# A change to a kernel

A Trainium2 kernel in raw Bass. Each change is traced through the code before it is run; then its result is given, and at the end why.

## The inputs

From the reference program:

~~~python
kernel_name = 'mk_prb_d1_jaxref_r8_80b134'
~~~

The reference program's inputs, by name, type and shape:

~~~text
L0_attn_x: float32 [4, 1024, 128]
L0_attn_wq: float32 [128, 128]
L0_attn_bq: float32 [128]
L0_attn_wk: float32 [128, 128]
L0_attn_bk: float32 [128]
L0_attn_wv: float32 [128, 128]
L0_attn_bv: float32 [128]
L0_attn_wo: float32 [128, 128]
L0_attn_bo: float32 [128]
L0_ffn_norm_scale: float32 [128]
L0_ffn_gate_w: float32 [32, 128]
L0_ffn_gate_b: float32 [32]
L0_ffn_w1: float32 [32, 256, 128]
L0_ffn_b1: float32 [32, 256]
L0_ffn_w2: float32 [32, 128, 128]
L0_ffn_b2: float32 [32, 128]
~~~

## The kernel

This version passes the check below. Parts that the changes do not touch are left out, as marked.

~~~python
from contextlib import ExitStack
import concourse.bass as bass
from concourse import mybir
F32 = mybir.dt.float32
BF16 = mybir.dt.bfloat16
I32 = mybir.dt.int32
U32 = mybir.dt.uint32
ALU = mybir.AluOpType
ACT = mybir.ActivationFunctionType
AX = mybir.AxisListType
P = 128
D = 128
BATCHES = 4
SEQ = 1024
TOKENS = BATCHES * SEQ
TILES = TOKENS // P
BT = SEQ // P
E = 32
K = 4
CAP = TOKENS + P
SLOT_TILES = 160
ROW = D + 2
DEST, WEIGHT = D, D + 1
NOWHERE = 1 << 20
DUMMY = E * CAP
WCOLS = 3 * D + 2
U = 10
SCALE = float(D) ** -0.5
MASKED = -1.0e9
LIMIT, ALPHA = 7.0, 1.702
EPS = 1e-5
SPREAD = K * BT
HALF = SPREAD // 2
ROUTE = 21
DLT, MEMBER, RANKS_READ, COMB = 1, 4, 6, 13
POS_AT = [17, 21]
RANK_STEP = 6
PADS = 8
PLAN = 15
PT_AT = [0, 2, 4, 6, 8, 9, 10, 11, 12]
def layer(nc, x, wqkv, bq, bk, bv, wo, bo, norm_scale, gate_wT, gate_b, experts, b2, out):
    slots = nc.dram_tensor("slots", [DUMMY + P, ROW], F32).ap()
    parts = nc.dram_tensor("parts", [TOKENS * K, D], F32).ap()
    plan_dram = nc.dram_tensor("plan", [2 * P, 2], I32).ap()
    ctx = ExitStack()
    with ctx:
        def sb(name, shape, dt=F32):
            return ctx.enter_context(nc.sbuf_tensor(name, shape, dt))
        def sem(name):
            return ctx.enter_context(nc.semaphore(name))
        xs = sb("xs", [P, TILES, D])
        wqkv_s = sb("wqkv_s", [P, 3, D])
        wo_s = sb("wo_s", [P, D])
        bias_s = sb("bias_s", [P, 3])
        bq_scaled = sb("bq_scaled", [P, 1])
        bv_b = sb("bv_b", [P, D])
        scale_b = sb("scale_b", [P, D])
        gate_b_b = sb("gate_b_b", [P, E])
        gate_raw = sb("gate_raw", [P, E])
        gate_s = sb("gate_s", [P, E])
        b2_s = sb("b2_s", [E + 1, D])
        ident = sb("ident", [P, P])
# ... lines 63 to 76 left out
        stat = sb("stat", [P, 3, TILES])
# ... lines 78 to 81 left out
        st_b = sb("st_b", [P, 3, BT])
        xn = sb("xn", [P, BT, D])
        tt = sb("tt", [P, BT, D])
        xnT = sb("xnT", [P, SEQ])
        qT = sb("qT", [P, SEQ])
        kT = sb("kT", [P, SEQ])
        v = sb("v", [P, BT, D])
# ... lines 89 to 102 left out
        comb = sb("comb", [P, BT, P])
        combT = sb("combT", [E + 1, SEQ])
# ... lines 105 to 128 left out
        wx = sb("wx", [P, U, WCOLS])
        xg = sb("xg", [P, U, ROW])
        xgT = sb("xgT", [P, 2, P])
        hg = sb("hg", [P, 2, P])
        hl = sb("hl", [P, 2, P])
        hl1 = sb("hl1", [P, 2, P])
        sl = sb("sl", [P, 2, P])
        hw = sb("hw", [P, 2, P])
        ye = sb("ye", [P, U, D])
        CH = 4
        LB = 4
# ... lines 140 to 142 left out
        big = ctx.enter_context(nc.psum_tensor("big", [P, 2, 1024], F32))
        mid = ctx.enter_context(nc.psum_tensor("mid", [P, 2, 512], F32))
        o_ps_t = ctx.enter_context(nc.psum_tensor("o_ps_t", [P, 512], F32))
        rt_ps_t = ctx.enter_context(nc.psum_tensor("rt_ps_t", [P, 512], F32))
# ... lines 147 to 149 left out
        const_loaded = sem("const_loaded")
        pool_const = sem("pool_const")
        dve_const = sem("dve_const")
        stats = sem("stats")
        xn_done, t_done, base_done, st_done = sem("xn_done"), sem("t_done"), sem("base_done"), sem("st_done")
        lg_done, top_done, route = sem("lg_done"), sem("top_done"), sem("route")
        v_done, masked, smax, ot_done = sem("v_done"), sem("masked"), sem("smax"), sem("ot_done")
        den_done, acc_done, b2_added = sem("den_done"), sem("acc_done"), sem("b2_added")
        xnT_ps, lg_ps, proj_ps, rank_ps = sem("xnT_ps"), sem("lg_ps"), sem("proj_ps"), sem("rank_ps")
        s_ps, pt_ps, o_ps, pr_ps = sem("s_ps"), sem("pt_ps"), sem("o_ps"), sem("pr_ps")
        ct_ps, b2_ps, cnt_ps = sem("ct_ps"), sem("b2_ps"), sem("cnt_ps")
        xnT_done, qk_done, ex_done, pay_done = sem("xnT_done"), sem("qk_done"), sem("ex_done"), sem("pay_done")
        p_done, pt_done, ct_done = sem("p_done"), sem("pt_done"), sem("ct_done")
# ... lines 163 to 166 left out
        padded = sem("padded")
        tile_in = [sem(f"tile_in{u}") for u in range(U)]
        xg_ps, xg_done, h_ps, g_done = sem("xg_ps"), sem("xg_done"), sem("h_ps"), sem("g_done")
        l_done, sl_done, hw_done = sem("l_done"), sem("sl_done"), sem("hw_done")
        y_ps, y_done = sem("y_ps"), sem("y_done")
        returned = [sem(f"returned{u}") for u in range(U)]
        sum_in = [sem(f"sum_in{b}") for b in range(LB)]
        summed, stored = sem("summed"), sem("stored")
        NCONST = 11
        block = ctx.enter_context(nc.Block())
        def head_start(eng, *sems):
            for s in sems:
                eng.sem_inc(s, 1)
        def upto(eng, s, n):
            if not isinstance(n, int) or n > 0:
                eng.wait_ge(s, n + 1)
        def bcast(ap, shape):
            return ap.broadcast_to(shape)
        @block.sync
        def _(sp):
# ... lines 187 to 191 left out
            sp.dma_start(bias_s[:, 2:3], norm_scale).then_inc(const_loaded, 16)
            sp.dma_start(gate_raw[:], gate_wT).then_inc(const_loaded, 16)
            sp.dma_start(gate_b_b[:], gate_b.partition_broadcast(P)).then_inc(const_loaded, 16)
            sp.dma_start(scale_b[:], norm_scale.rearrange("d a -> (d a)").partition_broadcast(P)).then_inc(const_loaded, 16)
            sp.dma_start(bv_b[:], bv.partition_broadcast(P)).then_inc(const_loaded, 16)
            sp.dma_start(wo_s[:], wo).then_inc(const_loaded, 16)
            sp.dma_start(b2_s[0:E, :], b2).then_inc(const_loaded, 16)
# ... lines 199 to 254 left out
            def const(ins, then=True):
                made[0] += 1
                ins.then_inc(pool_const, 1)
                if then:
                    pool.wait_ge(pool_const, made[0])
# ... lines 260 to 298 left out
        def _(pe):
            pe.wait_ge(const_loaded, 16 * NCONST)
            pe.wait_ge(pool_const, PAD_READY)
            pe.wait_ge(dve_const, DVE_CONST)
            head_start(pe, xnT_ps, lg_ps, proj_ps, rank_ps, s_ps, pt_ps, o_ps, pr_ps, ct_ps, b2_ps, xg_ps, h_ps, y_ps)
            def logits(r):
                upto(pe, pt_done, 12 * r - 12)
                upto(pe, v_done, 2 * r)
                for g in range(2):
                    upto(pe, xn_done, BT * r + 4 * (g + 1))
                    for j in range(4):
                        last = pe.transpose(mid[:, g, P * j:P * j + P], xn[:, 4 * g + j, :], ident[:])
                    last.then_inc(xnT_ps, 1)
                upto(pe, xnT_done, 2 * r + 2)
                upto(pe, acc_done, BT * r - BT)
                for j in range(BT):
                    last = pe.matmul(lg_ps_v[:, j, :], xnT[:, P * j:P * j + P], gate_s[:], start=True, stop=True)
                last.then_inc(lg_ps, 1)
# ... lines 317 to 322 left out
                    pe.matmul(rank_ps_v[:, j + 1:BT, :], ones_bf[:],
                              bcast(member[:, j, :].unsqueeze(1), [P, BT - 1 - j, E]), start=False, stop=False)
                pe.matmul(rank_ps_v, earlier[:], member[:], start=False, stop=True).then_inc(rank_ps, 1)
            def expert_bias(r):
                upto(pe, p_done, BT * r)
                upto(pe, route, ROUTE * r + COMB)
                for j in range(BT):
                    last = pe.transpose(big[:, 0, P * j:P * j + P], comb[:, j, :], ident[:])
                    if j % 4 == 3:
                        last.then_inc(ct_ps, 1)
                upto(pe, ct_done, 2 * r + 2)
                for j in range(BT):
                    last = pe.matmul(big[:, 1, P * j:P * j + P], combT[:, P * j:P * j + P], b2_s[:],
                                     start=True, stop=True)
                last.then_inc(b2_ps, 1)
            def project_in(c):
                upto(pe, ct_done, 2 * c + 2)
                upto(pe, b2_added, c + 1)
                upto(pe, pt_done, 12 * c)
                for g in range(2):
                    for w in range(2):
                        pe.matmul(big[:, g, 512 * w:512 * w + 512], wqkv_s[:, w, :],
                                  xnT[:, 512 * g:512 * g + 512], start=True, stop=True).then_inc(proj_ps, 1)
                    for j in range(4):
                        last = pe.matmul(mid[:, g, P * j:P * j + P], xnT[:, P * (4 * g + j):P * (4 * g + j + 1)],
                                         wqkv_s[:, 2, :], start=True, stop=True)
                    last.then_inc(proj_ps, 1)
            def scores(c, i):
                w = SEQ - P * i
                if i < 2:
                    upto(pe, qk_done, 4 * c + 4)
                else:
                    upto(pe, p_done, BT * c + i - 1)
                for a in range(0, w, 512):
                    n = min(512, w - a)
                    last = pe.matmul(big[:, i % 2, a:a + n], qT[:, P * i:P * i + P],
                                     kT[:, P * i + a:P * i + a + n], start=True, stop=True)
                last.then_inc(s_ps, 1)
            def transpose_probs(c, i, xnT_out):
                upto(pe, p_done, BT * c + i + 1)
                if i == 0:
                    upto(pe, v_done, 2 * c + 2)
                    upto(pe, xnT_done, 2 * c + xnT_out)
                else:
                    upto(pe, pt_done, 12 * c + PT_AT[i])
# ... lines 368 to 389 left out
                    upto(pe, route, rank_read)
                pe.matmul(rt_ps_t[:, 0:D], oT[:, i % 2, :], wo_s[:], start=True, stop=True).then_inc(pr_ps, 1)
            def attend(c, r):
                project_in(c)
                if r is not None:
                    logits(r)
                else:
                    upto(pe, route, ROUTE * BATCHES)
                    upto(pe, acc_done, BT * c)
                    pe.matmul(rt_ps_t[:, 0:E], ones_bf[:], seen[:], start=True, stop=True).then_inc(cnt_ps, 1)
                scores(c, 0)
                scores(c, 1)
                for i in range(BT + 2):
                    if i < BT:
                        transpose_probs(c, i, 2 if r is None else 4)
                    if i + 2 < BT:
                        scores(c, i + 2)
                    if i == RANK_STEP and r is not None:
                        ranks(r, BT * c + i - 2)
                    if 0 <= i - 1 < BT:
                        values(c, i - 1)
                    if 0 <= i - 2 < BT:
                        if i - 2 == 0:
                            if r is not None:
                                upto(pe, lg_done, BT * r + BT)
                            else:
                                pe.wait_ge(planned, 1)
                        project_out(c, i - 2, ROUTE * r + RANKS_READ if i == RANK_STEP and r is not None else None)
                if r is not None:
                    expert_bias(r)
            logits(0)
            ranks(0, None)
            expert_bias(0)
            with pe.Fori(0, BATCHES - 1) as c:
                attend(c, c + 1)
            attend(BATCHES - 1, None)
# ... lines 426 to 430 left out
            def tile_H(it, u):
                n = it * U + u
                upto(pe, xg_done, n + 1)
                upto(pe, l_done, 2 * n - 2 if u >= 1 else it * (2 * U))
                pe.matmul(big[:, u % 2, 512:512 + P], wx[:, u, 0:D], xgT[:, u % 2, :], start=True, stop=True)
                pe.matmul(big[:, u % 2, 512 + P:512 + 2 * P], wx[:, u, D:2 * D], xgT[:, u % 2, :],
                          start=True, stop=True).then_inc(h_ps, 1)
# ... lines 438 to 461 left out
        def _(act):
            act.wait_ge(const_loaded, 16 * NCONST)
            act.wait_ge(dve_const, DVE_CONST)
            head_start(act, xnT_done, qk_done, ex_done, pay_done, p_done, pt_done, ct_done, xg_done, sl_done, y_done)
            def rows_T(r):
                for g in range(2):
                    upto(act, xnT_ps, 2 * r + g + 1)
                    act.copy(xnT[:, 512 * g:512 * g + 512], mid[:, g, :]).then_inc(xnT_done, 1)
            def payload(r, g, free):
                if free is not None:
                    act.wait_ge(pay_free, free)
                for j in range(4 * g, 4 * g + 4):
                    upto(act, t_done, BT * r + j + 1)
                    act.copy(pay[:, K * j:K * j + K, 0:D], bcast(tt[:, j, :].unsqueeze(1), [P, K, D]))\
                       .then_inc(pay_done, 1)
            def top_exp(r):
                upto(act, route, ROUTE * r + DLT)
                act.activation(ex[:], dlt[:], ACT.Exp).then_inc(ex_done, 1)
            def comb_T(r):
                for g in range(2):
                    upto(act, ct_ps, 2 * r + g + 1)
                    act.copy(combT[:, 512 * g:512 * g + 512], big[0:E + 1, 0, 512 * g:512 * g + 512])\
                       .then_inc(ct_done, 1)
            def qk(c, g, w):
                upto(act, proj_ps, 6 * c + 3 * g + w + 1)
                act.activation((qT, kT)[w][:, 512 * g:512 * g + 512], big[:, g, 512 * w:512 * w + 512], ACT.Identity,
                               bias=(bq_scaled[:, 0:1], bias_s[:, 1:2])[w], scale=(SCALE, 1.0)[w]).then_inc(qk_done, 1)
            def exps(c, i):
                upto(act, smax, BT * c + i + 1)
                upto(act, pt_ps, 12 * c + (PT_AT[i - 1] if i >= 2 else 0))
                w = SEQ - P * i
                act.activation(prob[:, i % 2, 0:w], big[:, i % 2, 0:w], ACT.Exp, bias=neg_m[:, i:i + 1],
                               accum_out=rsum[:, i:i + 1]).then_inc(p_done, 1)
# ... lines 495 to 499 left out
                    upto(act, pt_ps, 12 * c + PT_AT[i] + m + 1)
                    act.copy(probT[:, i % 2, 512 * m:512 * m + n], mid[:, m, 0:n]).then_inc(pt_done, 1)
            def attend(c, r):
                for g in range(2):
                    for w in range(2):
                        qk(c, g, w)
                if r is not None:
                    rows_T(r)
                exps(c, 0)
                for i in range(BT):
                    if i + 1 < BT:
                        exps(c, i + 1)
                    if r is not None:
                        if i == 4:
                            top_exp(r)
                        if i == 6:
                            payload(r, 0, 2 * c + 1)
                    probs_T(c, i)
                if r is not None:
                    comb_T(r)
                    payload(r, 1, 2 * c + 2)
            rows_T(0)
            top_exp(0)
            payload(0, 0, None)
            payload(0, 1, None)
            comb_T(0)
            with act.Fori(0, BATCHES - 1) as c:
                attend(c, c + 1)
            attend(BATCHES - 1, None)
            def tile_X(it, u):
                n = it * U + u
                upto(act, xg_ps, n + 1)
                upto(act, h_ps, n - 1 if u >= 1 else it * U)
                act.copy(xgT[:, u % 2, :], big[:, u % 2, 0:P]).then_inc(xg_done, 1)
            def tile_S(it, u):
                n = it * U + u
                upto(act, g_done, n + 1)
# ... lines 537 to 559 left out
        def _(dve):
            n_const = [0]
            def const(ins):
                n_const[0] += 1
                ins.then_inc(dve_const, 1)
# ... lines 565 to 570 left out
            const(dve.memset(comb[:], 0.0))
            dve.wait_ge(dve_const, n_const[0])
            const(dve.memset(comb[:, :, E:E + 1], 1.0))
            dve.wait_ge(const_loaded, 16 * NCONST)
            const(dve.tensor_scalar(bq_scaled[:], bias_s[:, 0:1], SCALE, None, ALU.mult))
            const(dve.tensor_scalar(gate_s[:], gate_raw[:], bias_s[:, 2:3], None, ALU.mult))
            assert n_const[0] == DVE_CONST
            n_stat = [0]
            def stat_step(ins, wait=True):
                n_stat[0] += 1
                ins.then_inc(stats, 1)
                if wait:
                    dve.wait_ge(stats, n_stat[0])
            def inv_sqrt(dst, a, cols):
                bits, half, t = nbits[:, cols], nh[:, cols], nv[:, 0, cols]
                stat_step(dve.tensor_scalar(bits, a.bitcast(I32), -0.5, float(0x5F3759DF), ALU.mult, ALU.add), False)
                stat_step(dve.tensor_scalar(half, a, -0.5, None, ALU.mult))
                guess = bits.bitcast(F32)
                for step in range(4):
                    stat_step(dve.tensor_tensor(t, guess, guess, ALU.mult))
                    stat_step(dve.tensor_tensor(t, t, half, ALU.mult))
                    stat_step(dve.scalar_tensor_tensor(dst, t, 1.5, guess, ALU.add, ALU.mult))
                    guess = dst
            def statistics(b0, b1):
                for b in range(b0, b1):
                    dve.wait_ge(x_loaded[b], 16)
                    for j in range(BT):
                        stat_step(dve.bn_stats(bnst[:, j, :], xs[:, b * BT + j, :]), j == BT - 1)
                    for j in range(BT):
                        stat_step(dve.bn_aggr(mv[:, b * BT + j, :], bnst[:, j, :]), j == BT - 1)
                cols = slice(b0 * BT, b1 * BT)
                a, var = nu[:, cols], mv[:, cols, 1]
                stat_step(dve.tensor_copy(stat[:, 0, cols], mv[:, cols, 0]), False)
                stat_step(dve.tensor_scalar(a, var, EPS, None, ALU.add))
# ... lines 605 to 607 left out
                stat_step(dve.tensor_tensor(t, t, var, ALU.mult))
                stat_step(dve.tensor_scalar(a, t, EPS, None, ALU.add))
                inv_sqrt(stat[:, 2, cols], a, cols)
            head_start(dve, xn_done, t_done, base_done, st_done, lg_done, top_done, route, v_done, masked, smax,
                       ot_done, den_done, acc_done, b2_added, g_done, l_done, hw_done)
            def own(r, k):
                upto(dve, route, ROUTE * r + k)
            def normalise(r):
                dve.tensor_copy(st_b[:], stat[:, :, bass.ds(r * BT, BT)]).then_inc(st_done, 1)
                upto(dve, st_done, r + 1)
                for j in range(BT):
                    dve.tensor_scalar(xn[:, j, :], xs[:, bass.ds(r * BT + j, 1), :].rearrange("p a d -> p (a d)"),
                                      st_b[:, 0, j:j + 1], st_b[:, 1, j:j + 1], ALU.subtract, ALU.mult)\
                       .then_inc(xn_done, 1)
            def expert_rows(r):
                upto(dve, pay_done, BT * r)
                upto(dve, xn_done, BT * r + BT)
                for j in range(BT):
                    dve.scalar_tensor_tensor(tt[:, j, :], xn[:, j, :], st_b[:, 2, j:j + 1], scale_b[:],
                                             ALU.mult, ALU.mult).then_inc(t_done, 1)
            def start_output(r):
                rows = xs[:, bass.ds(r * BT, BT), :]
                dve.tensor_tensor(rows, rows, xn[:], ALU.add).then_inc(base_done, 1)
            def gate(r):
# ... lines 632 to 697 left out
                dve.tensor_scalar(ids[:, n], ids[:, n], float(K * SEQ), None, ALU.add).then_inc(route, 1)
                dve.scalar_tensor_tensor(pos[:, n], idxf[:].rearrange("p j k -> p (j k)")[:, n], float(CAP),
                                         rank[:, n], ALU.mult, ALU.add).then_inc(route, 1)
            def add_bias(r):
                upto(dve, b2_ps, r + 1)
                upto(dve, base_done, r + 1)
                rows = xs[:, bass.ds(r * BT, BT), :]
                dve.tensor_tensor(rows, rows, big[:, 1, :].rearrange("p (j d) -> p j d", d=D), ALU.add)\
                   .then_inc(b2_added, 1)
            def mask_max(c, i):
                w = SEQ - P * i
                wm = min(w, 2 * P)
                upto(dve, s_ps, BT * c + i + 1)
                dve.tensor_tensor(big[:, i % 2, 0:wm], big[:, i % 2, 0:wm], cap_mask[:, 0:wm], ALU.min)\
                   .then_inc(masked, 1)
                upto(dve, masked, BT * c + i + 1)
                dve.tensor_reduce(neg_m[:, i:i + 1], big[:, i % 2, 0:w], AX.X, ALU.max, negate=True).then_inc(smax, 1)
            def values_T(c, k):
                upto(dve, o_ps, BT * c + k + 1)
                dve.tensor_copy(oT[:, k % 2, :], o_ps_t[:, 0:P]).then_inc(ot_done, 1)
            def add_attention(c, k):
                if k == 0:
                    upto(dve, b2_added, c + 1)
                if k == BT - 1:
                    dve.tensor_tensor(rsum[:, k:k + 1], rsum[:, k:k + 1], extra[:], ALU.add).then_inc(den_done, 1)
                    upto(dve, den_done, (BT + 1) * c + BT)
# ... lines 724 to 727 left out
                dve.scalar_tensor_tensor(row, rt_ps_t[:, 0:D], rden[:, k:k + 1], row, ALU.mult, ALU.add)\
                   .then_inc(acc_done, 1)
            def attend(c, r):
                if r is not None:
                    normalise(r)
                for g in range(2):
                    upto(dve, proj_ps, 6 * c + 3 * g + 3)
                    dve.tensor_tensor(v[:, 4 * g:4 * g + 4, :], mid[:, g, :].rearrange("p (j d) -> p j d", d=D),
                                      bcast(bv_b[:].unsqueeze(1), [P, 4, D]), ALU.add).then_inc(v_done, 1)
                if r is not None:
                    expert_rows(r)
                else:
                    make_plan()
                between = {} if r is None else {
                    0: [gate], 1: [top], 2: [top_index], 3: [one_hot], 4: [members], 5: [members_sum, start_output],
                    6: [slot_ranks], 7: [weights, combine], 8: [], 9: []}
                mask_max(c, 0)
                mask_max(c, 1)
                for i in range(BT + 2):
                    if i + 2 < BT:
                        mask_max(c, i + 2)
                    for step in between.get(i, []):
                        step(r)
                    if 0 <= i - 1 < BT:
                        values_T(c, i - 1)
                    if 0 <= i - 2 < BT:
                        add_attention(c, i - 2)
                if r is not None:
                    address(r, 0, 2 * c + 1)
                    add_bias(r)
                    address(r, 1, 2 * c + 2)
            n_plan = [0]
            def plan_step(ins):
                n_plan[0] += 1
                ins.then_inc(planned, 1)
                dve.wait_ge(planned, n_plan[0])
# ... lines 764 to 779 left out
                plan_step(dve.tensor_scalar(plan[:, :, 1], loc[:], float(DUMMY), None, ALU.min))
                plan_step(dve.scalar_tensor_tensor(pad_at[:], iota_e[:], float(CAP), cnt[:], ALU.mult, ALU.add))
                assert n_plan[0] == PLAN
            statistics(0, 1)
            normalise(0)
            expert_rows(0)
            for step in (gate, top, top_index, one_hot, members, members_sum, slot_ranks, weights, combine):
                step(0)
            address(0, 0, None)
            address(0, 1, None)
            start_output(0)
            add_bias(0)
            statistics(1, BATCHES)
            with dve.Fori(0, BATCHES - 1) as c:
                attend(c, c + 1)
            attend(BATCHES - 1, None)
            def tile_HW(it, u):
                n = it * U + u
                upto(dve, sl_done, n + 1)
                upto(dve, l_done, 2 * n + 2)
                upto(dve, y_ps, n - 1 if u >= 1 else it * U)
                dve.tensor_tensor(hw[:, u % 2, :], hl1[:, u % 2, :], sl[:, u % 2, :], ALU.mult).then_inc(hw_done, 1)
            def tile_G(it, u):
                n = it * U + u
                upto(dve, h_ps, n + 1)
                upto(dve, sl_done, n - 1 if u >= 1 else it * U)
                dve.tensor_scalar(hg[:, u % 2, :], big[:, u % 2, 512:512 + P], wx[:, u, 3 * D:3 * D + 1], LIMIT,
                                  ALU.add, ALU.min).then_inc(g_done, 1)
                dve.tensor_scalar(hl[:, u % 2, :], big[:, u % 2, 512 + P:512 + 2 * P], wx[:, u, 3 * D + 1:3 * D + 2],
                                  LIMIT, ALU.add, ALU.min).then_inc(l_done, 1)
                upto(dve, l_done, 2 * n + 1)
                dve.tensor_scalar(hl1[:, u % 2, :], hl[:, u % 2, :], -LIMIT, 1.0, ALU.max, ALU.add).then_inc(l_done, 1)
            turns = SLOT_TILES // U
            for u in range(2):
                tile_G(0, u)
# ... lines 815 to 832 left out
PAD_READY = 14
DVE_CONST = 9
def kernel(**inputs):
# ... lines 836 to 840 left out
    b1 = a["f_b1"].reshape(E, D, 2)
# ... lines 842 to 852 left out
    args = [nc.dram_tensor(n, v.shape, mybir.dt.from_np(v.dtype), kind="ExternalInput").ap() for n, v in arrays.items()]
    out = nc.dram_tensor("out", (TOKENS, D), F32, kind="ExternalOutput").ap()
# ... lines 855 to 858 left out
~~~

## The check

Each version is built for the chip and then run in the instruction-level simulator with its race detector on. The run must end, and the outputs must be finite and agree with the reference within bounds. A version can fail by a data race, a semaphore race, a deadlock, NaN or inf, wrong values, a read of memory that it has not written, or a refusal by the build. The simulator fills memory that was never written with NaN and refuses most reads of bytes that still belong to an earlier tile. The race detector takes semaphore waits and drains, with what follows from them, as order. Queue order serves between TensorE's matmuls and transposes, except in the row-tile case below; on another engine it does not order a compute instruction's write after an earlier compute instruction's read, whatever the distance. It also counts as data races, when nothing orders them, two engines on one PSUM bank and 32-partition quadrant, reads included; two matmuls from different row tiles of one tiling mode into one bank and quadrant; and two Pool instructions in which different Q7 cores both read or both write the same 16 partitions, the cores being counted from each operand's start partition. A wait on an engine's compute instruction covers its earlier compute instructions. Most reads of SBUF or PSUM bytes last written under another tensor's name are refused, padding included.

## Change 1, to the kernel above

~~~diff
--- before.py
+++ after.py
@@ -34,7 +34,7 @@
 ROUTE = 21
 DLT, MEMBER, RANKS_READ, COMB = 1, 4, 6, 13
 POS_AT = [17, 21]
-RANK_STEP = 6
+RANK_STEP = 5
 PADS = 8
 PLAN = 15
 PT_AT = [0, 2, 4, 6, 8, 9, 10, 11, 12]
@@ -54,7 +54,6 @@
         bias_s = sb("bias_s", [P, 3])
         bq_scaled = sb("bq_scaled", [P, 1])
         bv_b = sb("bv_b", [P, D])
-        scale_b = sb("scale_b", [P, D])
         gate_b_b = sb("gate_b_b", [P, E])
         gate_raw = sb("gate_raw", [P, E])
         gate_s = sb("gate_s", [P, E])
@@ -82,6 +81,7 @@
         st_b = sb("st_b", [P, 3, BT])
         xn = sb("xn", [P, BT, D])
         tt = sb("tt", [P, BT, D])
+        rs_b = sb("rs_b", [P, BT])
         xnT = sb("xnT", [P, SEQ])
         qT = sb("qT", [P, SEQ])
         kT = sb("kT", [P, SEQ])
@@ -131,7 +131,7 @@
         xgT = sb("xgT", [P, 2, P])
         hg = sb("hg", [P, 2, P])
         hl = sb("hl", [P, 2, P])
-        hl1 = sb("hl1", [P, 2, P])
+        b1p = sb("b1p", [P, U])
         sl = sb("sl", [P, 2, P])
         hw = sb("hw", [P, 2, P])
         ye = sb("ye", [P, U, D])
@@ -151,11 +151,11 @@
         pool_const = sem("pool_const")
         dve_const = sem("dve_const")
         stats = sem("stats")
-        xn_done, t_done, base_done, st_done = sem("xn_done"), sem("t_done"), sem("base_done"), sem("st_done")
+        xn_done, rs_done, tt_done, base_done, st_done = sem("xn_done"), sem("rs_done"), sem("tt_done"), sem("base_done"), sem("st_done")
         lg_done, top_done, route = sem("lg_done"), sem("top_done"), sem("route")
         v_done, masked, smax, ot_done = sem("v_done"), sem("masked"), sem("smax"), sem("ot_done")
         den_done, acc_done, b2_added = sem("den_done"), sem("acc_done"), sem("b2_added")
-        xnT_ps, lg_ps, proj_ps, rank_ps = sem("xnT_ps"), sem("lg_ps"), sem("proj_ps"), sem("rank_ps")
+        xnT_ps, lg_ps, qk_ps, v_ps, rank_ps = sem("xnT_ps"), sem("lg_ps"), sem("qk_ps"), sem("v_ps"), sem("rank_ps")
         s_ps, pt_ps, o_ps, pr_ps = sem("s_ps"), sem("pt_ps"), sem("o_ps"), sem("pr_ps")
         ct_ps, b2_ps, cnt_ps = sem("ct_ps"), sem("b2_ps"), sem("cnt_ps")
         xnT_done, qk_done, ex_done, pay_done = sem("xnT_done"), sem("qk_done"), sem("ex_done"), sem("pay_done")
@@ -167,12 +167,12 @@
         padded = sem("padded")
         tile_in = [sem(f"tile_in{u}") for u in range(U)]
         xg_ps, xg_done, h_ps, g_done = sem("xg_ps"), sem("xg_done"), sem("h_ps"), sem("g_done")
-        l_done, sl_done, hw_done = sem("l_done"), sem("sl_done"), sem("hw_done")
+        b1p_done, l_done, sl_done, hw_done = sem("b1p_done"), sem("l_done"), sem("sl_done"), sem("hw_done")
         y_ps, y_done = sem("y_ps"), sem("y_done")
         returned = [sem(f"returned{u}") for u in range(U)]
         sum_in = [sem(f"sum_in{b}") for b in range(LB)]
         summed, stored = sem("summed"), sem("stored")
-        NCONST = 11
+        NCONST = 10
         block = ctx.enter_context(nc.Block())
         def head_start(eng, *sems):
             for s in sems:
@@ -192,7 +192,6 @@
             sp.dma_start(bias_s[:, 2:3], norm_scale).then_inc(const_loaded, 16)
             sp.dma_start(gate_raw[:], gate_wT).then_inc(const_loaded, 16)
             sp.dma_start(gate_b_b[:], gate_b.partition_broadcast(P)).then_inc(const_loaded, 16)
-            sp.dma_start(scale_b[:], norm_scale.rearrange("d a -> (d a)").partition_broadcast(P)).then_inc(const_loaded, 16)
             sp.dma_start(bv_b[:], bv.partition_broadcast(P)).then_inc(const_loaded, 16)
             sp.dma_start(wo_s[:], wo).then_inc(const_loaded, 16)
             sp.dma_start(b2_s[0:E, :], b2).then_inc(const_loaded, 16)
@@ -300,15 +299,15 @@
             pe.wait_ge(const_loaded, 16 * NCONST)
             pe.wait_ge(pool_const, PAD_READY)
             pe.wait_ge(dve_const, DVE_CONST)
-            head_start(pe, xnT_ps, lg_ps, proj_ps, rank_ps, s_ps, pt_ps, o_ps, pr_ps, ct_ps, b2_ps, xg_ps, h_ps, y_ps)
-            def logits(r):
+            head_start(pe, xnT_ps, lg_ps, qk_ps, v_ps, rank_ps, s_ps, pt_ps, o_ps, pr_ps, ct_ps, b2_ps, xg_ps, h_ps, y_ps)
+            def rows_T(r):
                 upto(pe, pt_done, 12 * r - 12)
-                upto(pe, v_done, 2 * r)
                 for g in range(2):
                     upto(pe, xn_done, BT * r + 4 * (g + 1))
                     for j in range(4):
                         last = pe.transpose(mid[:, g, P * j:P * j + P], xn[:, 4 * g + j, :], ident[:])
                     last.then_inc(xnT_ps, 1)
+            def logits(r):
                 upto(pe, xnT_done, 2 * r + 2)
                 upto(pe, acc_done, BT * r - BT)
                 for j in range(BT):
@@ -323,34 +322,42 @@
                     pe.matmul(rank_ps_v[:, j + 1:BT, :], ones_bf[:],
                               bcast(member[:, j, :].unsqueeze(1), [P, BT - 1 - j, E]), start=False, stop=False)
                 pe.matmul(rank_ps_v, earlier[:], member[:], start=False, stop=True).then_inc(rank_ps, 1)
-            def expert_bias(r):
-                upto(pe, p_done, BT * r)
-                upto(pe, route, ROUTE * r + COMB)
-                for j in range(BT):
-                    last = pe.transpose(big[:, 0, P * j:P * j + P], comb[:, j, :], ident[:])
-                    if j % 4 == 3:
-                        last.then_inc(ct_ps, 1)
-                upto(pe, ct_done, 2 * r + 2)
-                for j in range(BT):
-                    last = pe.matmul(big[:, 1, P * j:P * j + P], combT[:, P * j:P * j + P], b2_s[:],
-                                     start=True, stop=True)
-                last.then_inc(b2_ps, 1)
-            def project_in(c):
-                upto(pe, ct_done, 2 * c + 2)
-                upto(pe, b2_added, c + 1)
-                upto(pe, pt_done, 12 * c)
+            def comb_T(c):
+                upto(pe, route, ROUTE * c + COMB)
                 for g in range(2):
-                    for w in range(2):
-                        pe.matmul(big[:, g, 512 * w:512 * w + 512], wqkv_s[:, w, :],
-                                  xnT[:, 512 * g:512 * g + 512], start=True, stop=True).then_inc(proj_ps, 1)
+                    upto(pe, p_done, BT * c + 3 + g)
                     for j in range(4):
-                        last = pe.matmul(mid[:, g, P * j:P * j + P], xnT[:, P * (4 * g + j):P * (4 * g + j + 1)],
-                                         wqkv_s[:, 2, :], start=True, stop=True)
-                    last.then_inc(proj_ps, 1)
+                        last = pe.transpose(big[:, g, 512 + P * j:512 + P * j + P], comb[:, 4 * g + j, :], ident[:])
+                    last.then_inc(ct_ps, 1)
+            def expert_bias(c):
+                for g in range(2):
+                    upto(pe, ct_done, 2 * c + g + 1)
+                    for j in range(4):
+                        last = pe.matmul(big[:, g, 512 + P * j:512 + P * j + P],
+                                         combT[:, P * (4 * g + j):P * (4 * g + j + 1)], b2_s[:], start=True, stop=True)
+                    last.then_inc(b2_ps, 1)
+            def project_qk(r, g):
+                for w in range(2):
+                    if g == 0:
+                        upto(pe, b2_added, 2 * r - 1 + w)
+                    else:
+                        upto(pe, qk_done, 4 * r + 1 + w)
+                    pe.matmul(big[:, w, 512:1024], wqkv_s[:, w, :], xnT[:, 512 * g:512 * g + 512],
+                              start=True, stop=True).then_inc(qk_ps, 1)
+            def project_v(r):
+                for g in range(2):
+                    upto(pe, qk_done, 4 * r + 3 + g)
+                    for j in range(4):
+                        last = pe.matmul(big[:, g, 512 + P * j:512 + P * j + P],
+                                         xnT[:, P * (4 * g + j):P * (4 * g + j + 1)], wqkv_s[:, 2, :],
+                                         start=True, stop=True)
+                    last.then_inc(v_ps, 1)
             def scores(c, i):
                 w = SEQ - P * i
                 if i < 2:
                     upto(pe, qk_done, 4 * c + 4)
+                    upto(pe, p_done, BT * c)
+                    upto(pe, v_done, 2 * c + 1 + i)
                 else:
                     upto(pe, p_done, BT * c + i - 1)
                 for a in range(0, w, 512):
@@ -361,7 +368,7 @@
             def transpose_probs(c, i, xnT_out):
                 upto(pe, p_done, BT * c + i + 1)
                 if i == 0:
-                    upto(pe, v_done, 2 * c + 2)
+                    upto(pe, pt_done, 12 * c)
                     upto(pe, xnT_done, 2 * c + xnT_out)
                 else:
                     upto(pe, pt_done, 12 * c + PT_AT[i])
@@ -390,22 +397,29 @@
                     upto(pe, route, rank_read)
                 pe.matmul(rt_ps_t[:, 0:D], oT[:, i % 2, :], wo_s[:], start=True, stop=True).then_inc(pr_ps, 1)
             def attend(c, r):
-                project_in(c)
+                scores(c, 0)
+                scores(c, 1)
                 if r is not None:
-                    logits(r)
+                    rows_T(r)
                 else:
                     upto(pe, route, ROUTE * BATCHES)
                     upto(pe, acc_done, BT * c)
                     pe.matmul(rt_ps_t[:, 0:E], ones_bf[:], seen[:], start=True, stop=True).then_inc(cnt_ps, 1)
-                scores(c, 0)
-                scores(c, 1)
                 for i in range(BT + 2):
                     if i < BT:
                         transpose_probs(c, i, 2 if r is None else 4)
+                    if i == 0 and r is not None:
+                        logits(r)
                     if i + 2 < BT:
                         scores(c, i + 2)
                     if i == RANK_STEP and r is not None:
                         ranks(r, BT * c + i - 2)
+                    if i == 4:
+                        comb_T(c)
+                    if i == 5:
+                        expert_bias(c)
+                    if i in (6, 7) and r is not None:
+                        project_qk(r, i - 6)
                     if 0 <= i - 1 < BT:
                         values(c, i - 1)
                     if 0 <= i - 2 < BT:
@@ -415,11 +429,14 @@
                             else:
                                 pe.wait_ge(planned, 1)
                         project_out(c, i - 2, ROUTE * r + RANKS_READ if i == RANK_STEP and r is not None else None)
-                if r is not None:
-                    expert_bias(r)
+                    if i == BT and r is not None:
+                        project_v(r)
+            rows_T(0)
             logits(0)
+            for g in range(2):
+                project_qk(0, g)
+            project_v(0)
             ranks(0, None)
-            expert_bias(0)
             with pe.Fori(0, BATCHES - 1) as c:
                 attend(c, c + 1)
             attend(BATCHES - 1, None)
@@ -431,7 +448,7 @@
             def tile_H(it, u):
                 n = it * U + u
                 upto(pe, xg_done, n + 1)
-                upto(pe, l_done, 2 * n - 2 if u >= 1 else it * (2 * U))
+                upto(pe, l_done, n - 1 if u >= 1 else it * U)
                 pe.matmul(big[:, u % 2, 512:512 + P], wx[:, u, 0:D], xgT[:, u % 2, :], start=True, stop=True)
                 pe.matmul(big[:, u % 2, 512 + P:512 + 2 * P], wx[:, u, D:2 * D], xgT[:, u % 2, :],
                           start=True, stop=True).then_inc(h_ps, 1)
@@ -462,16 +479,23 @@
         def _(act):
             act.wait_ge(const_loaded, 16 * NCONST)
             act.wait_ge(dve_const, DVE_CONST)
-            head_start(act, xnT_done, qk_done, ex_done, pay_done, p_done, pt_done, ct_done, xg_done, sl_done, y_done)
+            head_start(act, xnT_done, rs_done, tt_done, qk_done, ex_done, pay_done, p_done, pt_done, ct_done, xg_done, sl_done, y_done)
             def rows_T(r):
                 for g in range(2):
                     upto(act, xnT_ps, 2 * r + g + 1)
                     act.copy(xnT[:, 512 * g:512 * g + 512], mid[:, g, :]).then_inc(xnT_done, 1)
+            def row_scales(r):
+                act.copy(rs_b[:], stat[:, 2, bass.ds(r * BT, BT)]).then_inc(rs_done, 1)
+            def rms_rows(r):
+                upto(act, rs_done, r + 1)
+                upto(act, pay_done, BT * r)
+                for j in range(BT):
+                    act.activation(tt[:, j, :], xn[:, j, :], ACT.Copy, scale=rs_b[:, j:j + 1]).then_inc(tt_done, 1)
             def payload(r, g, free):
                 if free is not None:
                     act.wait_ge(pay_free, free)
+                upto(act, tt_done, BT * r + BT)
                 for j in range(4 * g, 4 * g + 4):
-                    upto(act, t_done, BT * r + j + 1)
                     act.copy(pay[:, K * j:K * j + K, 0:D], bcast(tt[:, j, :].unsqueeze(1), [P, K, D]))\
                        .then_inc(pay_done, 1)
             def top_exp(r):
@@ -480,11 +504,11 @@
             def comb_T(r):
                 for g in range(2):
                     upto(act, ct_ps, 2 * r + g + 1)
-                    act.copy(combT[:, 512 * g:512 * g + 512], big[0:E + 1, 0, 512 * g:512 * g + 512])\
+                    act.copy(combT[:, 512 * g:512 * g + 512], big[0:E + 1, g, 512:1024])\
                        .then_inc(ct_done, 1)
             def qk(c, g, w):
-                upto(act, proj_ps, 6 * c + 3 * g + w + 1)
-                act.activation((qT, kT)[w][:, 512 * g:512 * g + 512], big[:, g, 512 * w:512 * w + 512], ACT.Identity,
+                upto(act, qk_ps, 4 * c + 2 * g + w + 1)
+                act.activation((qT, kT)[w][:, 512 * g:512 * g + 512], big[:, w, 512:1024], ACT.Identity,
                                bias=(bq_scaled[:, 0:1], bias_s[:, 1:2])[w], scale=(SCALE, 1.0)[w]).then_inc(qk_done, 1)
             def exps(c, i):
                 upto(act, smax, BT * c + i + 1)
@@ -500,29 +524,36 @@
                     upto(act, pt_ps, 12 * c + PT_AT[i] + m + 1)
                     act.copy(probT[:, i % 2, 512 * m:512 * m + n], mid[:, m, 0:n]).then_inc(pt_done, 1)
             def attend(c, r):
-                for g in range(2):
-                    for w in range(2):
-                        qk(c, g, w)
+                exps(c, 0)
                 if r is not None:
                     rows_T(r)
-                exps(c, 0)
+                    row_scales(r)
                 for i in range(BT):
                     if i + 1 < BT:
                         exps(c, i + 1)
-                    if r is not None:
-                        if i == 4:
-                            top_exp(r)
-                        if i == 6:
-                            payload(r, 0, 2 * c + 1)
+                    if i == 3 and r is not None:
+                        top_exp(r)
                     probs_T(c, i)
+                    if i == 1 and r is not None:
+                        rms_rows(r)
+                    if i == 4:
+                        comb_T(c)
+                    if i == 5 and r is not None:
+                        payload(r, 0, 2 * c + 1)
+                    if i in (6, 7) and r is not None:
+                        for w in range(2):
+                            qk(r, i - 6, w)
                 if r is not None:
-                    comb_T(r)
                     payload(r, 1, 2 * c + 2)
             rows_T(0)
+            row_scales(0)
+            rms_rows(0)
+            for g in range(2):
+                for w in range(2):
+                    qk(0, g, w)
             top_exp(0)
             payload(0, 0, None)
             payload(0, 1, None)
-            comb_T(0)
             with act.Fori(0, BATCHES - 1) as c:
                 attend(c, c + 1)
             attend(BATCHES - 1, None)
@@ -530,7 +561,7 @@
                 n = it * U + u
                 upto(act, xg_ps, n + 1)
                 upto(act, h_ps, n - 1 if u >= 1 else it * U)
-                act.copy(xgT[:, u % 2, :], big[:, u % 2, 0:P]).then_inc(xg_done, 1)
+                act.activation(xgT[:, u % 2, :], big[:, u % 2, 0:P], ACT.Copy, scale=bias_s[:, 2:3]).then_inc(xg_done, 1)
             def tile_S(it, u):
                 n = it * U + u
                 upto(act, g_done, n + 1)
@@ -571,10 +602,6 @@
             const(dve.memset(comb[:], 0.0))
             dve.wait_ge(dve_const, n_const[0])
             const(dve.memset(comb[:, :, E:E + 1], 1.0))
-            dve.wait_ge(const_loaded, 16 * NCONST)
-            const(dve.tensor_scalar(bq_scaled[:], bias_s[:, 0:1], SCALE, None, ALU.mult))
-            const(dve.tensor_scalar(gate_s[:], gate_raw[:], bias_s[:, 2:3], None, ALU.mult))
-            assert n_const[0] == DVE_CONST
             n_stat = [0]
             def stat_step(ins, wait=True):
                 n_stat[0] += 1
@@ -586,18 +613,19 @@
                 stat_step(dve.tensor_scalar(bits, a.bitcast(I32), -0.5, float(0x5F3759DF), ALU.mult, ALU.add), False)
                 stat_step(dve.tensor_scalar(half, a, -0.5, None, ALU.mult))
                 guess = bits.bitcast(F32)
-                for step in range(4):
+                for step in range(3):
                     stat_step(dve.tensor_tensor(t, guess, guess, ALU.mult))
                     stat_step(dve.tensor_tensor(t, t, half, ALU.mult))
                     stat_step(dve.scalar_tensor_tensor(dst, t, 1.5, guess, ALU.add, ALU.mult))
                     guess = dst
-            def statistics(b0, b1):
+            def moments(b0, b1):
                 for b in range(b0, b1):
                     dve.wait_ge(x_loaded[b], 16)
                     for j in range(BT):
                         stat_step(dve.bn_stats(bnst[:, j, :], xs[:, b * BT + j, :]), j == BT - 1)
                     for j in range(BT):
                         stat_step(dve.bn_aggr(mv[:, b * BT + j, :], bnst[:, j, :]), j == BT - 1)
+            def scales(b0, b1):
                 cols = slice(b0 * BT, b1 * BT)
                 a, var = nu[:, cols], mv[:, cols, 1]
                 stat_step(dve.tensor_copy(stat[:, 0, cols], mv[:, cols, 0]), False)
@@ -608,24 +636,20 @@
                 stat_step(dve.tensor_tensor(t, t, var, ALU.mult))
                 stat_step(dve.tensor_scalar(a, t, EPS, None, ALU.add))
                 inv_sqrt(stat[:, 2, cols], a, cols)
-            head_start(dve, xn_done, t_done, base_done, st_done, lg_done, top_done, route, v_done, masked, smax,
-                       ot_done, den_done, acc_done, b2_added, g_done, l_done, hw_done)
+            head_start(dve, xn_done, base_done, st_done, lg_done, top_done, route, v_done, masked, smax,
+                       ot_done, den_done, acc_done, b2_added, g_done, b1p_done, l_done, hw_done)
             def own(r, k):
                 upto(dve, route, ROUTE * r + k)
             def normalise(r):
                 dve.tensor_copy(st_b[:], stat[:, :, bass.ds(r * BT, BT)]).then_inc(st_done, 1)
                 upto(dve, st_done, r + 1)
+                upto(dve, tt_done, BT * r)
                 for j in range(BT):
                     dve.tensor_scalar(xn[:, j, :], xs[:, bass.ds(r * BT + j, 1), :].rearrange("p a d -> p (a d)"),
                                       st_b[:, 0, j:j + 1], st_b[:, 1, j:j + 1], ALU.subtract, ALU.mult)\
                        .then_inc(xn_done, 1)
-            def expert_rows(r):
-                upto(dve, pay_done, BT * r)
+            def start_output(r):
                 upto(dve, xn_done, BT * r + BT)
-                for j in range(BT):
-                    dve.scalar_tensor_tensor(tt[:, j, :], xn[:, j, :], st_b[:, 2, j:j + 1], scale_b[:],
-                                             ALU.mult, ALU.mult).then_inc(t_done, 1)
-            def start_output(r):
                 rows = xs[:, bass.ds(r * BT, BT), :]
                 dve.tensor_tensor(rows, rows, xn[:], ALU.add).then_inc(base_done, 1)
             def gate(r):
@@ -698,12 +722,19 @@
                 dve.tensor_scalar(ids[:, n], ids[:, n], float(K * SEQ), None, ALU.add).then_inc(route, 1)
                 dve.scalar_tensor_tensor(pos[:, n], idxf[:].rearrange("p j k -> p (j k)")[:, n], float(CAP),
                                          rank[:, n], ALU.mult, ALU.add).then_inc(route, 1)
-            def add_bias(r):
-                upto(dve, b2_ps, r + 1)
-                upto(dve, base_done, r + 1)
-                rows = xs[:, bass.ds(r * BT, BT), :]
-                dve.tensor_tensor(rows, rows, big[:, 1, :].rearrange("p (j d) -> p j d", d=D), ALU.add)\
+            def add_bias(c, g):
+                upto(dve, b2_ps, 2 * c + g + 1)
+                if g == 0:
+                    upto(dve, acc_done, BT * c + 4)
+                rows = xs[:, bass.ds(c * BT + 4 * g, 4), :]
+                dve.tensor_tensor(rows, rows, big[:, g, 512:1024].rearrange("p (j d) -> p j d", d=D), ALU.add)\
                    .then_inc(b2_added, 1)
+            def values_in(r):
+                for g in range(2):
+                    upto(dve, v_ps, 2 * r + g + 1)
+                    dve.tensor_tensor(v[:, 4 * g:4 * g + 4, :],
+                                      big[:, g, 512:1024].rearrange("p (j d) -> p j d", d=D),
+                                      bcast(bv_b[:].unsqueeze(1), [P, 4, D]), ALU.add).then_inc(v_done, 1)
             def mask_max(c, i):
                 w = SEQ - P * i
                 wm = min(w, 2 * P)
@@ -717,7 +748,9 @@
                 dve.tensor_copy(oT[:, k % 2, :], o_ps_t[:, 0:P]).then_inc(ot_done, 1)
             def add_attention(c, k):
                 if k == 0:
-                    upto(dve, b2_added, c + 1)
+                    upto(dve, base_done, c + 1)
+                if k >= 4:
+                    upto(dve, b2_added, 2 * c + 2)
                 if k == BT - 1:
                     dve.tensor_tensor(rsum[:, k:k + 1], rsum[:, k:k + 1], extra[:], ALU.add).then_inc(den_done, 1)
                     upto(dve, den_done, (BT + 1) * c + BT)
@@ -728,33 +761,32 @@
                 dve.scalar_tensor_tensor(row, rt_ps_t[:, 0:D], rden[:, k:k + 1], row, ALU.mult, ALU.add)\
                    .then_inc(acc_done, 1)
             def attend(c, r):
+                between = {
+                    1: [gate, top], 2: [top_index], 3: [one_hot, members], 4: [members_sum, start_output],
+                    5: [slot_ranks], 6: [weights], 7: [combine]} if r is not None else {}
+                mask_max(c, 0)
                 if r is not None:
                     normalise(r)
-                for g in range(2):
-                    upto(dve, proj_ps, 6 * c + 3 * g + 3)
-                    dve.tensor_tensor(v[:, 4 * g:4 * g + 4, :], mid[:, g, :].rearrange("p (j d) -> p j d", d=D),
-                                      bcast(bv_b[:].unsqueeze(1), [P, 4, D]), ALU.add).then_inc(v_done, 1)
-                if r is not None:
-                    expert_rows(r)
-                else:
+                mask_max(c, 1)
+                if r is None:
                     make_plan()
-                between = {} if r is None else {
-                    0: [gate], 1: [top], 2: [top_index], 3: [one_hot], 4: [members], 5: [members_sum, start_output],
-                    6: [slot_ranks], 7: [weights, combine], 8: [], 9: []}
-                mask_max(c, 0)
-                mask_max(c, 1)
                 for i in range(BT + 2):
                     if i + 2 < BT:
                         mask_max(c, i + 2)
                     for step in between.get(i, []):
                         step(r)
+                    if i == 6:
+                        add_bias(c, 0)
+                        add_bias(c, 1)
                     if 0 <= i - 1 < BT:
                         values_T(c, i - 1)
+                    if i == 7 and r is not None:
+                        address(r, 0, 2 * c + 1)
                     if 0 <= i - 2 < BT:
                         add_attention(c, i - 2)
+                    if i == BT and r is not None:
+                        values_in(r)
                 if r is not None:
-                    address(r, 0, 2 * c + 1)
-                    add_bias(r)
                     address(r, 1, 2 * c + 2)
             n_plan = [0]
             def plan_step(ins):
@@ -780,35 +812,44 @@
                 plan_step(dve.tensor_scalar(plan[:, :, 1], loc[:], float(DUMMY), None, ALU.min))
                 plan_step(dve.scalar_tensor_tensor(pad_at[:], iota_e[:], float(CAP), cnt[:], ALU.mult, ALU.add))
                 assert n_plan[0] == PLAN
-            statistics(0, 1)
+            moments(0, 1)
+            scales(0, 1)
             normalise(0)
-            expert_rows(0)
-            for step in (gate, top, top_index, one_hot, members, members_sum, slot_ranks, weights, combine):
+            dve.wait_ge(const_loaded, 16 * NCONST)
+            const(dve.tensor_scalar(bq_scaled[:], bias_s[:, 0:1], SCALE, None, ALU.mult))
+            const(dve.tensor_scalar(gate_s[:], gate_raw[:], bias_s[:, 2:3], None, ALU.mult))
+            assert n_const[0] == DVE_CONST
+            moments(1, BATCHES)
+            for step in (gate, top, top_index, one_hot, members, members_sum):
+                step(0)
+            values_in(0)
+            for step in (slot_ranks, weights, combine):
                 step(0)
             address(0, 0, None)
             address(0, 1, None)
             start_output(0)
-            add_bias(0)
-            statistics(1, BATCHES)
+            scales(1, BATCHES)
             with dve.Fori(0, BATCHES - 1) as c:
                 attend(c, c + 1)
             attend(BATCHES - 1, None)
             def tile_HW(it, u):
                 n = it * U + u
                 upto(dve, sl_done, n + 1)
-                upto(dve, l_done, 2 * n + 2)
+                upto(dve, l_done, n + 1)
                 upto(dve, y_ps, n - 1 if u >= 1 else it * U)
-                dve.tensor_tensor(hw[:, u % 2, :], hl1[:, u % 2, :], sl[:, u % 2, :], ALU.mult).then_inc(hw_done, 1)
+                dve.scalar_tensor_tensor(hw[:, u % 2, :], hl[:, u % 2, :], 1.0 - LIMIT, sl[:, u % 2, :],
+                                         ALU.max, ALU.mult).then_inc(hw_done, 1)
             def tile_G(it, u):
                 n = it * U + u
                 upto(dve, h_ps, n + 1)
+                dve.tensor_scalar(b1p[:, u:u + 1], wx[:, u, 3 * D + 1:3 * D + 2], 1.0, None, ALU.add)\
+                   .then_inc(b1p_done, 1)
                 upto(dve, sl_done, n - 1 if u >= 1 else it * U)
                 dve.tensor_scalar(hg[:, u % 2, :], big[:, u % 2, 512:512 + P], wx[:, u, 3 * D:3 * D + 1], LIMIT,
                                   ALU.add, ALU.min).then_inc(g_done, 1)
-                dve.tensor_scalar(hl[:, u % 2, :], big[:, u % 2, 512 + P:512 + 2 * P], wx[:, u, 3 * D + 1:3 * D + 2],
-                                  LIMIT, ALU.add, ALU.min).then_inc(l_done, 1)
-                upto(dve, l_done, 2 * n + 1)
-                dve.tensor_scalar(hl1[:, u % 2, :], hl[:, u % 2, :], -LIMIT, 1.0, ALU.max, ALU.add).then_inc(l_done, 1)
+                upto(dve, b1p_done, n + 1)
+                dve.tensor_scalar(hl[:, u % 2, :], big[:, u % 2, 512 + P:512 + 2 * P], b1p[:, u:u + 1],
+                                  1.0 + LIMIT, ALU.add, ALU.min).then_inc(l_done, 1)
             turns = SLOT_TILES // U
             for u in range(2):
                 tile_G(0, u)
~~~

### Trace

1. The hunks, in the diff's order.
- `RANK_STEP` goes 6 to 5. `scale_b` and its DMA go, and `NCONST` goes 11 to 10.
- `rs_b [P,8]` and `b1p [P,10]` are added, and `hl1` goes.
- Semaphores: `t_done` and `proj_ps` go; `rs_done`, `tt_done`, `qk_ps`, `v_ps` and `b1p_done` come.
- PE: `rows_T` is split from `logits`. `comb_T(c)`, `expert_bias(c)` and `project_v(r)` use `big[:, g, 512:1024]`, and `project_qk(r,g)` uses `big[:, w, 512:1024]`. The waits of `scores` and `transpose_probs` change, `attend` is reordered, and `tile_H` counts one `l_done` per tile.
- ACT: `row_scales` and `rms_rows` are new; `comb_T` and `qk` read other columns; `tile_X` scales by `bias_s[:, 2:3]`.
- DVE: two constants move, Newton has 3 steps, and `statistics` is split. `normalise`, `start_output`, `add_bias`, `values_in`, `add_attention`, `attend`, the prologue, `tile_HW` and `tile_G` change.

2. Constants. One of the counted DMAs is gone, so 16*10 matches. PE and ACT wait `dve_const` 9, while DVE first does `moments(0,1)`, `scales` and `normalise(0)`. `upto(dve, tt_done, BT * r)` has n=0 there and emits no wait, so nothing on this path needs PE or ACT. The two constants follow before `gate(0)`. The count reaches the asserted 9.

3. Banks of `big`: [0,0:512] is A, [0,512:] is B, [1,0:512] is C, [1,512:] is D. Score widths are 1024, 896, 768, 640, 512, 384, 256 and 128. B is last used by score 2 and D by score 3. `comb_T(c)` waits `p_done` 8c+3 before B and 8c+4 before D, so exps 2 and 3 have read them. Scores 4 to 7 touch only A and C.

4. B and D from there on. ACT copies each; `expert_bias` waits `ct_done` 2c+g+1 before overwriting. DVE waits `b2_ps` 2c+g+1 and increments `b2_added` to 2c+1, then 2c+2. `project_qk(r,0)` with r=c+1 waits 2r-1+w, which is 2c+1 for B and 2c+2 for D. `project_qk(r,1)` waits `qk_done` 4r+1+w, exactly the `qk(r,0,w)` that reads that bank. `project_v` waits 4r+3+g, the reads `qk(r,1,g)`. Next turn `scores(c,0)` waits `v_done` 2c+1 for B and `scores(c,1)` waits 2c+2 for D; `p_done` 8c covers A and C. For c=0 the prologue gives `v_done` 2 and `qk_done` 4. At c=3 the counts are 7, 8 and 16, all reached in turn 2.

5. Are qT, kT and v overwritten early? All scores of c are issued by PE step i=5, and `project_qk(r,0)` is at i=6. ACT waits `qk_ps`, and matmuls complete in order by the Trainium skill's "TensorE: Matmul & The Clock Gate", so the score reads are over. `values(c,7)` is issued at i=8 before `project_v(r)`, whose `v_ps` DVE awaits before writing `v`.

6. xnT and mid. `rows_T(r)` on PE waits `pt_done` 12r-12 = 12c, all copies of the previous turn. `transpose_probs(c,0)` waits `xnT_done` 2c+4, the copies of batch r, or 2c+2 in the last turn. ACT overwrites xnT after `xnT_ps` 2r+1, which PE raises after `project_v(c)`. In the prologue, `logits(0)` waits `xnT_done` 2 before mid is used again.

7. `rms_rows` reads `xn` with no `xn_done` wait. Does anything order it? ACT's `rows_T(r)` has already waited `xnT_ps` 2r+2, and PE raised that after `xn_done` 8r+8. The same chain covers `stat[:, 2]`, written by DVE before `normalise(r)`; `scales(1, BATCHES)` precedes `normalise(1)`. RAW on `rs_b` has `rs_done` r+1. Its WAR against `rms_rows(r-1)` is covered by `upto(act, tt_done, ...)` in the previous payloads. `tt` is reused after `pay_done` 8r.

8. `normalise(r)` overwrites `xn`. ACT's reads are covered by `tt_done` 8r, and PE's by the chain through them. DVE's own read in `start_output(c)` needs more than queue order, since the check does not order a write after an earlier read on DVE. `mask_max(c,0)` stands in front with `upto(dve, masked, 8c+1)`, a wait on a later DVE instruction, which covers it. `st_b` is covered alike.

9. xs. `start_output(r)` waits `xn_done` before writing rows it read. `add_attention(c,0)` waits `base_done` c+1, raised one turn earlier. `add_bias(c,0)` waits `acc_done` 8c+4 for rows 0 to 3; rows 4 to 7 wait `b2_added` 2c+2. Every row receives the same terms, rows 0 to 3 in another order.

10. Is `comb` overwritten before PE reads it? `combine(r)` runs at DVE i=7. At i=6 DVE waited `b2_ps` 2c+1, raised after `comb_T(c)` on PE. `comb_T(c)` asks `route` 21c+13, reached in the previous turn or the prologue.

11. Deadlock, turn c with r. PE i=4: `comb_T`; ACT i=4: its copies; PE i=5: scores 7, `ranks`, `expert_bias`. `ranks` waits `acc_done` 8c+3, and `project_out` 0 to 2 were issued through i=4. DVE i=5 has `slot_ranks` before `add_attention(3)`, while PE's `project_out(3)` waits RANKS_READ: a forward order. `project_qk` at i=6 waits DVE's i=6 `add_bias`, whose needs are PE i=5 and `top_exp` at ACT i=3. `top_index` is at DVE i=2, so `top_exp` can run. `project_qk(r,1)` at i=7 needs ACT's i=6 work, itself behind only PE i=6. PE i=8 gives `v_ps` after `project_out(6)`, and DVE takes it after `add_attention(6)`. No cycle.

12. Prologue: PE does rows, logits, qk, v, ranks; DVE does gate to `members_sum`, then `values_in(0)`, then `slot_ranks`. ACT does `qk(0)` before `top_exp(0)`. Every need points to an earlier item. The address calls and `pay_free` follow the old route order: 13, then 17, then 21. The interior of `address` is left out; its moved first half asks for 2c+1, the previous batch's first half.

13. Last turn: PE issues two scores, then the count matmul; DVE does both masks, then `make_plan`. No crossing. The interior of `make_plan` is left out. Before the tiles reuse B, PE's `project_out` needs late `ot_done` increments issued after `add_bias`; that wait is in a left-out line.

14. Tiles. `hl` is now read by `tile_HW`. Can `tile_G(n)` overwrite it under the read of n-2? The order of calls in `turn` is left out, but any earlier-issued HW is covered because `upto(dve, b1p_done, n + 1)` waits on a newer DVE instruction. `b1p` is written after `h_ps`, so wx is present. `tile_H` waits `l_done` n-1, covering G of n-2; at u=0 it waits it*U, G of n-1, as strong as the old 2U*it.

15. Values. min(x+b+1, 8), then max with -6, equals clamp(x+b, -7, 7)+1. Norm scale is per feature; after the transpose the features are partitions, so `bias_s[:, 2:3]` applies it, as the removed `scale_b` did. Newton squares the error: about 3e-2, 2e-3, 5e-6, then rounding, so three steps suffice. Copy with a `[P,1]` scale is an ACTIVATE operand form; "ScalarE: Activation LUTs" allows pointer scale, and no printed line refuses it for Copy.

16. Weighing. No printed line produces a fault. The riskiest new access is the reuse of B and D by four producers, closed by `upto(pe, b2_added, 2 * r - 1 + w)` and `upto(pe, v_done, 2 * c + 1 + i)`. The `xn` read without its own wait closes through `xnT_ps`. The remaining risk sits in left-out waits. The forecast is that the version passes.

Verdict before the run: it passes the check (chance of passing: 86 in 100).

### Result

The version passed the check.

## Why change 1 passed

A near version deadlocked:

~~~text
DeadlockException: Deadlock detected!
simulate(): machine quiescent with 11 timeline(s) still parked — deadlock:
  Core 0: DVE waits for PE, PE waits for DVE.
  The program has branches, so an instruction said to be still to come may never run.
  Core 0: DVE is stuck at I-2552 (TensorCopy, kernel.py:748): o_ps (Sem130) is 6 and must be >= 7. PE I-831 (Matmult, kernel.py:387) adds 1 on each pass of its loop, and PE is stuck in that loop at I-977; 15 more instructions would add to it.
[cut]
~~~

From that version to this one:

~~~diff
--- before.py
+++ after.py
@@ -776,9 +776,9 @@
                     for step in between.get(i, []):
                         step(r)
-                    if 0 <= i - 1 < BT:
-                        values_T(c, i - 1)
                     if i == 6:
                         add_bias(c, 0)
                         add_bias(c, 1)
+                    if 0 <= i - 1 < BT:
+                        values_T(c, i - 1)
                     if i == 7 and r is not None:
                         address(r, 0, 2 * c + 1)
~~~

The easiest place to break is DVE step i=6 of `attend`. PE at i=6 issues `project_qk(r, 0)`, whose `upto(pe, b2_added, 2 * r - 1 + w)` asks for both `b2_added` increments of batch c (2c+1, 2c+2), and only afterwards `values(c, 5)`. The passing version calls `add_bias(c, 0)` and `add_bias(c, 1)` before `values_T(c, i - 1)`. They need `b2_ps` from `expert_bias(c)` at PE i=5 and `acc_done` 8c+4 from `add_attention(c, 3)` at DVE i=5, so both can run while PE waits.

The near version puts `values_T` first. Its message shows `o_ps` at 6, needing 7. With the head start of 1, `upto(dve, o_ps, BT * c + k + 1)` gives c=0, k=5, which is `values_T(0, 5)` at i=6. DVE waits for `values(0, 5)`; PE stands before it, likely at the `b2_added` wait of `project_qk(1, 0)` (the message gives only I-977). The increments PE needs are behind the stuck DVE copy. The call order alone differs between the two versions.

The deciding rule comes from the code and the message: each engine takes its waits in program order, so two engines must not each wait for an item behind the other's wait.

On a chip. No chip run of this version is shown, and a pass in the simulator leaves that open.

The trace in hindsight. The forecast was right. Step 11 decided it: it gives the needs of `add_bias` as PE i=5 and `top_exp`, which rules out a cycle there, but it never says that `add_bias` stands before `values_T(c, 5)`, the one order the near run shows to matter.

One statement is false in step 11: "itself behind only PE i=6". Before `qk(r, 0, w)`, ACT also passes `exps(c, 7)`, which waits `smax` 8c+8 from DVE i=5, and `payload(r, 0, 2 * c + 1)`, which waits `pay_free`. The `smax` wait points back to an earlier DVE step.

The `acc_done` wait in `ranks` (step 11), the interiors of `address` and `make_plan` (steps 12, 13), the `ot_done` wait (step 13) and the order inside `turn` (step 14) rested on left-out lines. The pass settles them for the simulator only.

To carry over. When work that frees a PSUM bank is moved into a pipelined loop, check within the same step that the freeing instruction stands before any wait on a result that the other engine issues only after its own wait for that bank.
